# A change to a kernel

A Trainium2 kernel in raw Bass. Each change is traced through the code before it is run; then its result is given, and at the end why.

## The inputs

From the reference program:

~~~python
kernel_name = 'mk_seq_postln_d1_jaxref_r4_a902ff'
_drawn_inputs = setup_inputs
def setup_inputs(seed: int=0):
    np.random.seed(seed)
    _w = jnp.asarray
    def _L0_attn_setup():
        import jax, jax.numpy as jnp
        import numpy as np
        DIM = 256
        N_HEADS = 16
        HEAD_DIM = DIM // N_HEADS
        SCALE = HEAD_DIM ** (-0.5)
        key = jax.random.key(seed)
        k1, k2, k3 = jax.random.split(key, 3)
        x = jax.random.normal(k1, (4, 512, DIM), dtype=jnp.float32)
        w_qkv = jax.random.normal(k2, (DIM, 3 * DIM), dtype=jnp.float32) * DIM ** (-0.5)
        w_proj = jax.random.normal(k3, (DIM, DIM), dtype=jnp.float32) * DIM ** (-0.5)
        b_proj = jnp.zeros((DIM,), dtype=jnp.float32)
        return {'x': x, 'w_qkv': w_qkv, 'w_proj': w_proj, 'b_proj': b_proj}
    _L0_attn_in = _L0_attn_setup()
    def _L0_ffn_setup():
        import jax, jax.numpy as jnp
        import numpy as np
        B, C, D = (2, 512, 256)
        I = 512
        E, K = (8, 2)
        CF = 1.25
        key = jax.random.key(seed)
        k1, k2, k3, k4 = jax.random.split(key, 4)
        scale = 0.02
        return {'hidden_states': jax.random.normal(k1, (B, C, D), jnp.float32), 'Wg': jax.random.normal(k2, (E, D), jnp.float32) * scale, 'W1': jax.random.normal(k3, (E, D, 2 * I), jnp.float32) * scale, 'W2': jax.random.normal(k4, (E, I, D), jnp.float32) * scale}
    _L0_ffn_in = _L0_ffn_setup()
    _d = {'L0_attn_x': _L0_attn_in['x'], 'L0_attn_w_qkv': _L0_attn_in['w_qkv'], 'L0_attn_w_proj': _L0_attn_in['w_proj'], 'L0_attn_b_proj': _L0_attn_in['b_proj'], 'L0_ffn_Wg': _L0_ffn_in['Wg'], 'L0_ffn_W1': _L0_ffn_in['W1'], 'L0_ffn_W2': _L0_ffn_in['W2']}
    _x0 = _d['L0_attn_x']
    _d['L0_attn_x'] = jax.random.normal(jax.random.fold_in(jax.random.key(seed), 1), (32, 512, 256), dtype=_x0.dtype)
    del _x0
    return _d
def setup_inputs(seed=0):
    import zlib
    import numpy as np
    out = dict(_drawn_inputs(seed))
    spreads = {'L0_attn_b_proj': (0.0, 0.1)}
    factors = {'L0_ffn_Wg': 3.652, 'L0_ffn_W1': 3.188, 'L0_ffn_W2': 3.181}
    for name, (base, spread) in spreads.items():
        noise = np.random.default_rng([zlib.crc32(name.encode()), seed]).standard_normal(out[name].shape)
        drawn = base * np.exp(spread * noise) if base else spread * noise
        out[name] = jnp.asarray(drawn.astype(out[name].dtype))
    for name, factor in factors.items():
        out[name] = (out[name] * factor).astype(out[name].dtype)
    return out
~~~

## The kernel

This version passes the check below. Parts that the changes do not touch are left out, as marked.

~~~python
from contextlib import ExitStack
import concourse.bass as bass
from concourse import mybir
P = 128
TILES = 4
SEQ = P * TILES
DIM = 256
KT = DIM // P
HEADS = 16
HD = DIM // HEADS
GROUPS = 4
HG = HEADS // GROUPS
GP = HG * HD
TERMS = 3
STACK = TERMS * HD
AUG = 2
HALF = P // 2
PAIRS = HG // 2
UNITS = HG * TILES
ALL = GROUPS * UNITS
RING = 8
ROWS = 3
EXPERTS = 8
# ... lines 24 to 26 left out
SCALE = HD ** -0.5
EPS = 1e-5
ROW = DIM + 4
C_ID, C_DIFF, C_G1, C_E0 = DIM, DIM + 1, DIM + 2, DIM + 3
COL = 32
FAR = 1 << 20
F32 = mybir.dt.float32
F32R = mybir.dt.float32r
BF16 = mybir.dt.bfloat16
U32 = mybir.dt.uint32
ALU = mybir.AluOpType
ACT = mybir.ActivationFunctionType
# ... lines 39 to 58 stand in the diff
for c_, order_ in enumerate(ORDER):
    for step_ in order_:
        if isinstance(step_, int):
            STEPS.append(("pair", c_ // TILES, HG * (c_ % TILES) + step_))
        else:
            STEPS.append(("values" if step_ == "pv" else "round", c_, step_))
NAMES = [step_[2] for step_ in STEPS if step_[0] == "round"]
OFFSETS = {"xT": 1, "qk": 1, "v": 1, "turn": -1, "oT": -1, "proj": -1, "peak": 0,
# ... lines 67 to 73 stand in the diff
PIECES = [piece_ for n_ in NAMES for piece_ in pieces_of(n_)]
BY_DVE = [piece_ for piece_ in PIECES if piece_[0].rstrip("0123") in BY_DVE_KINDS]
BY_ACT = [piece_ for piece_ in PIECES if piece_ not in BY_DVE]
BANKS = 7
TURNS = []
for kind_, where_, which_ in STEPS:
    if kind_ == "pair":
        TURNS += [("rows", where_ * UNITS + which_), ("cols", where_ * UNITS + which_)]
    elif kind_ == "round":
        TURNS += [("round", piece_) for piece_ in pieces_of(which_)]
PLACE = {turn: i for i, turn in enumerate(TURNS)}
# ... lines 85 to 93 left out
def wait_emptied(engine, s_free, by_and_value):
    by, value = by_and_value
    wait(engine, s_free[by], value)
class Iteration:
    def __init__(self, pair, odd, n_seq, filling=False):
# ... lines 99 to 101 left out
        self.odd = odd % 2
        self.known = isinstance(pair, int)
        self.n_seq = n_seq
    def on(self, offset):
        return not self.known or 0 <= self.b + offset < self.n_seq
    def counted(self, last, shift, items, offset):
        total = 0
        for c in range(-1, self.b + shift + 1):
            for item in items:
                total += 0 <= c + offset(item) < self.n_seq
                if c == self.b + shift and item == last:
# ... lines 113 to 116 left out
    def emptied(self, name, shift=0, piece=-1):
        last = pieces_of(name)[piece]
        by = int(last in BY_DVE)
        return by, self.counted(last, shift, BY_DVE if by else BY_ACT, lambda piece: OFFSET[piece[0]])
    def pairs(self, offset):
        return (self.pair + (self.odd + offset) // 2) * 16 + 16
    def bank(self, turn):
        return (self.b * len(TURNS) + PLACE[turn]) % BANKS
    def before(self, turn):
        i, ago = PLACE[turn] - BANKS, 0
        while True:
            if i < 0:
                i, ago = i + len(TURNS), ago + 1
            kind, which = TURNS[i]
# ... lines 131 to 162 left out
def attention(nc, x, w_qkv, w_proj, b_proj, w_gate, x1_dram, table, stacks, probs, weights):
    n_seq = x.shape[0]
    cap = table.shape[0] // EXPERTS
    per = cap // SEQ
    assert cap % SEQ == 0 and per % 2 == 0 and per <= n_seq - 2
# ... lines 168 to 170 left out
    with ExitStack() as ctx:
        def sb(name, shape, dt=F32):
            return ctx.enter_context(nc.sbuf_tensor(name, shape, dt))
# ... lines 174 to 177 left out
        ps = [psum(f"ps{i}", [P, SEQ]) for i in range(BANKS)]
        ps_pv = psum("ps_pv", [P, SEQ])
        ident = sb("ident", [P, P])
        before = sb("before", [P, P], BF16)
# ... lines 182 to 184 left out
        w_in = sb("w_in", [P, KT, 3 * DIM])
        w_qk_hi = sb("w_qk_hi", [P, KT, 4, P], F32R)
        w_qk_lo = sb("w_qk_lo", [P, KT, 4, P], F32R)
        w_v_hi = sb("w_v_hi", [P, KT, DIM], F32R)
        w_v_lo = sb("w_v_lo", [P, KT, DIM], F32R)
        w_out = sb("w_out", [P, KT, DIM])
        bias = sb("bias", [P, DIM])
        gate_rows = sb("gate_rows", [EXPERTS, DIM])
        gate_t = sb("gate_t", [P, KT, COL])
        blank = sb("blank", [P, TILES, ROW])
        xs = [sb(f"xs{i}", [P, TILES, DIM]) for i in range(2)]
        xb = [sb(f"xb{i}", [P, TILES, DIM]) for i in range(2)]
        x_t = sb("x_t", [P, KT, SEQ])
        x_t_hi = sb("x_t_hi", [P, KT, SEQ], F32R)
        x_t_lo = sb("x_t_lo", [P, KT, SEQ], F32R)
        qk = [sb(f"qk{i}", [P, 2, SEQ]) for i in range(2)]
        v_part = sb("v_part", [P, SEQ])
        qk_hi = [sb(f"qk_hi{i}", [P, 4, SEQ], F32R) for i in range(2)]
        qk_lo = [sb(f"qk_lo{i}", [P, 4, SEQ], F32R) for i in range(2)]
        v = [sb(f"v{i}", [P, TILES, HEADS, HD + 1]) for i in range(2)]
        q_stack, k_stack = stacks[:GROUPS], stacks[GROUPS:]
        peak = [sb(f"peak{i}", [P, UNITS]) for i in range(2)]
# ... lines 207 to 214 stand in the diff
        stats = sb("stats", [P, TILES, 6])
        mv = sb("mv", [P, TILES, 2])
        var_eps = sb("var_eps", [P, TILES])
        rstd = sb("rstd", [P, TILES])
        row = [sb(f"row{i}", [P, TILES, ROW]) for i in range(2)]
        x1_t = sb("x1_t", [P, KT, SEQ])
        logit_t = sb("logit_t", [P, SEQ // 2])
        logit = sb("logit", [P, TILES, EXPERTS])
# ... lines 223 to 262 left out
        s_free = [sem("s_free_act"), sem("s_free_dve")]
        s_xhi, s_xlo = sem("s_xhi"), sem("s_xlo")
        s_hi, s_lo = sem("s_hi"), sem("s_lo")
        s_qk, s_v = sem("s_qk"), sem("s_v")
        s_rsum, s_o = sem("s_rsum"), sem("s_o")
# ... lines 268 to 283 left out
        def _(sp):
            sp.dma_start(xs[0][:].rearrange("p t c -> p (t c)"), x_rows[0]).then_inc(s_x[0], 16)
            sp.dma_start(w_in[:], w_qkv.rearrange("(k p) n -> p k n", p=P)).then_inc(s_weights, 16)
            sp.dma_start(w_out[:], w_proj.rearrange("(k p) n -> p k n", p=P)).then_inc(s_weights, 16)
            sp.dma_start(gate_rows[:], w_gate).then_inc(s_weights, 16)
            sp.dma_start(bias[:], b_proj.rearrange("(a n) -> a n", a=1).to_broadcast([P, DIM])).then_inc(s_weights, 16)
            sp.dma_start(xs[1][:].rearrange("p t c -> p (t c)"), x_rows[1]).then_inc(s_x[1], 16)
            def body(it):
                b = it.b
                for s in range(4):
                    g, off = (s + 1) % 4, 0 if s < 3 else 1
                    if it.on(off):
                        wait(sp, s_cols, (b + (off - 1)) * 64 + (UNITS * (g + 1)))
# ... lines 297 to 303 left out
                        for half_ in range(2):
                            part = slice(first + half_ * (GP // 2), first + (half_ + 1) * (GP // 2))
                            for r, (a, c) in enumerate([(hi, hi), (lo, hi), (hi, lo)]):
                                rows = slice(HALF * half_ + HD * r, HALF * half_ + HD * (r + 1))
                                sp.dma_start(q_stack[g][rows].bitcast(F32), a[part, m, :].bitcast(F32)).then_inc(s_stack[g], 16)
                                sp.dma_start(k_stack[g][rows].bitcast(F32), c[part, 2 + m, :].bitcast(F32)).then_inc(s_stack[g], 16)
                    g, off = (s - 1) % 4, 0 if s > 0 else -1
                    if it.on(off):
                        wait_emptied(sp, s_free, it.emptied(f"peak{g}"))
                        for half_ in range(2):
                            rows = slice(HALF * half_ + STACK, HALF * half_ + STACK + AUG)
                            sp.dma_start(q_stack[g][rows].bitcast(F32),
                                         peak_rows[g % 2][half_ * UNITS:(half_ + 1) * UNITS]).then_inc(s_aug[g], 16)
                    if s == 0 and it.on(-2):
                        wait(sp, s_x1, (b - 1) * TILES)
                        settle(sp, s_waited_sp)
                        sp.dma_start(x1_rows[b - 2], row[it.odd][:, :, 0:DIM]).then_inc(s_y, 16)
                    if s == 3 and it.on(2) and not (it.known and b < 0):
                        wait(sp, s_xb, b + 1)
                        settle(sp, s_waited_sp)
                        if it.on(0):
                            sp.wait_ge(s_full, it.full("xT", -1))
                            settle(sp, s_waited_sp)
                        sp.dma_start(xs[it.odd][:].rearrange("p t c -> p (t c)"), x_rows[b + 2]).then_inc(s_x[it.odd], 16)
                    if s == 3 and it.known and b == n_seq:
                        sp.wait_ge(s_pv, n_seq * UNITS)
# ... lines 330 to 340 left out
        def _(pool):
            pool.memset(ident[:], 0.0).then_inc(s_const, 1)
# ... lines 343 to 351 left out
            pool.affine_select(out=ident[:], in_=ident[:], compare_op=ALU.not_equal, fill=1.0, base=0,
# ... lines 353 to 357 left out
            for g in range(GROUPS):
                for half_ in range(2):
                    rows = slice(HALF * half_ + 32, HALF * half_ + HALF)
                    if g + half_ == 0:
                        pool.wait_ge(s_blank, 2)
                    else:
                        pool.wait_ge(s_pad, 2 * g + half_)
                    pool.memset(k_stack[g][rows].bitcast(F32), 1.0).then_inc(s_pad, 1)
            pool.wait_ge(s_pad, 2 * GROUPS)
# ... lines 367 to 372 stand in the diff
                        pool.tensor_copy(x_t_hi[:, n, :], x_t[:, n, :]).then_inc(s_xhi, 1)
                        pool.wait_ge(s_xhi, (b + 1) * KT + (n + 1))
                        pool.tensor_tensor(x_t_lo[:, n, :], x_t[:, n, :], x_t_hi[:, n, :].bitcast(F32),
# ... lines 376 to 381 stand in the diff
                        pool.tensor_copy(qk_hi[par][:, n, :], qk[n % 2][:, 0]).then_inc(s_hi, 1)
                        pool.wait_ge(s_hi, (b + 1) * 4 + (n + 1))
                        pool.tensor_tensor(qk_lo[par][:, n, :], qk[n % 2][:, 0], qk_hi[par][:, n, :].bitcast(F32),
                                           ALU.subtract).then_inc(s_lo, 1)
                if it.on(-2):
                    pool.wait_ge(s_slot, b - 1)
                    pool.wait_ge(s_fill, (b - 1) * (16 * EXPERTS) if it.filling else 16 * EXPERTS * per)
                    settle(pool, s_waited_pool)
                    for k in range(TOPK):
                        for t in range(TILES):
                            c = k * TILES + t
                            pool.indirect_dma_start(
                                table, bass.IndirectOffsetOnAxis(ap=slot[:, c:c + 1], axis=0), row[it.odd][:, t, :], None,
                                bounds_check=table.shape[0] - 1, oob_is_err=False).then_inc(s_scatter, 16)
                if it.on(-1):
                    pool.wait_ge(s_bn, 8 * b)
                    settle(pool, s_waited_pool)
                    pool.tensor_scalar(var_eps[:], mv[:, :, 1], EPS, None, ALU.add).then_inc(s_pool, 1)
                    pool.wait_ge(s_pool, 2 * b - 1)
                    pool.tensor_tensor(rstd[:], var_eps[:], half[:], ALU.pow).then_inc(s_pool, 1)
                    pool.wait_ge(s_pool, 2 * b)
                    wait(pool, s_scatter, (b - 2) * (16 * TOPK * TILES))
                    wait(pool, s_y, (b - 2) * 16)
                    settle(pool, s_waited_pool)
                    for t in range(0 if it.known and b == n_seq else TILES):
# ... lines 407 to 417 stand in the diff
                        wait_emptied(pool, s_free, it.emptied("proj1"))
                    pool.tensor_tensor(xb[(it.odd + 1) % 2][:], xs[1 - it.odd][:],
                                       bias[:].rearrange("p (a c) -> p a c", a=1).to_broadcast([P, TILES, DIM]),
                                       ALU.add).then_inc(s_xb, 1)
            iterations(pool, n_seq, body, per)
            pool.wait_ge(s_scatter, 16 * TOPK * TILES * n_seq)
        @block.tensor
        def _(pe):
            pe.wait_ge(s_weights, 64)
            pe.wait_ge(s_const, 8)
            for k in range(KT):
                last = pe.transpose(ps[0][:, k * EXPERTS:(k + 1) * EXPERTS], gate_rows[:, k * P:(k + 1) * P],
                                    ident[0:EXPERTS, 0:EXPERTS])
            last.then_inc(s_gate, 1)
# ... lines 432 to 434 left out
            def wait_bank(it, turn):
                kind, which, ago = it.before(turn)
                if kind == "rows":
                    wait(pe, s_max, (it.b - ago) * ALL + (which + 1))
                elif kind == "cols":
                    g, off = cols_of(which // UNITS)
                    wait(pe, s_exp, (it.b + (off - ago)) * ALL + (UNITS * g + which % UNITS + 1))
                elif kind == "round":
                    wait_emptied(pe, s_free, it.emptied(which[0], -ago, which[1]))
            def round_(it, name):
                b = it.b
                banks = [ps[it.bank(("round", piece))] for piece in pieces_of(name)]
                ps_m = banks[0]
                for piece in pieces_of(name):
                    wait_bank(it, ("round", piece))
                kind, n = name.rstrip("0123"), int(name[-1]) if name[-1].isdigit() else 0
                def result_of(earlier, shift=0):
                    wait_emptied(pe, s_free, it.emptied(earlier, shift))
                def turn_halves(tiles):
                    for i, tile in enumerate(tiles):
                        for a, bank in enumerate(banks):
                            part = slice(a * HALF, (a + 1) * HALF)
                            last = pe.transpose(bank[0:tile.shape[1], i * HALF:(i + 1) * HALF], tile[part],
                                                ident[part, part])
                    return last
                if kind == "peak":
                    pe.wait_ge(s_parts, (b + OFFSET[name]) * GROUPS + (n + 1))
                    last = pe.transpose(ps_m[0:2 * UNITS, 0:P], peak_parts[n % 2][:].bitcast(F32), ident[:])
                elif kind == "xT":
                    pe.wait_ge(s_x[1 - it.odd], it.pairs(1))
                    last = turn_halves([xs[1 - it.odd][:, t, k * P:(k + 1) * P] for k in range(KT) for t in range(TILES)])
                elif kind == "qk":
                    if n == 0:
                        pe.wait_ge(s_xlo, (b + 1) * KT + KT)
                    for k in range(KT):
                        for p, (w, tok) in enumerate([(w_qk_hi, x_t_hi), (w_qk_hi, x_t_lo), (w_qk_lo, x_t_hi)]):
                            for a, bank in enumerate(banks):
                                part = slice(a * HALF, (a + 1) * HALF)
                                last = pe.matmul(bank[:], w[part, k, n, :], tok[part, k, :], start=k + p == 0,
                                                 stop=(k, p) == (KT - 1, 2))
                elif kind == "v":
                    for t in range(2):
                        tok = slice((2 * n + t) * P, (2 * n + t + 1) * P)
                        for k in range(KT):
                            for p, (xt, w) in enumerate([(x_t_hi, w_v_hi), (x_t_hi, w_v_lo), (x_t_lo, w_v_hi)]):
                                for a, bank in enumerate(banks):
                                    part = slice(a * HALF, (a + 1) * HALF)
                                    last = pe.matmul(bank[:, t * DIM:(t + 1) * DIM], xt[part, k, tok], w[part, k, :],
# ... lines 483 to 489 stand in the diff
                elif kind == "proj":
                    if n == 0:
                        result_of("oT")
# ... lines 493 to 502 stand in the diff
                elif kind == "logit":
                    result_of("x1T")
                    for h in range(2):
                        for k in range(KT):
                            c = COL * (KT * h + k)
                            last = pe.matmul(ps_m[c:c + COL, 0:2 * P].rearrange("p (c q) -> p c q", c=2), gate_t[:, k, :],
                                             x1_t[:, k, :].rearrange("p (c h q) -> p h c q", c=2, h=2)[:, h],
                                             start=True, stop=True)
                elif kind == "logitT":
                    result_of("logit")
                    for c in range(2):
                        last = pe.transpose(ps_m[:, c * P:(c + 1) * P], logit_t[:, c * P:(c + 1) * P], ident[:])
                else:
                    pe.wait_ge(s_route, (b - 2) * ROUTE + COUNTED)
                    pe.matmul(ps_m[:, 0:EXPERTS], before[:], row_count[:], start=True, stop=False)
                    last = pe.matmul(ps_m[:, 0:EXPERTS], ones[:], carry[:], start=False, stop=True)
                last.then_inc(s_full, 1)
            def body(it):
                b = it.b
                def pair(s, j):
                    n = s * UNITS + j
                    if it.on(0):
# ... lines 525 to 528 left out
                        part = slice(HALF * half_, HALF * half_ + STACK)
                        pe.matmul(ps[it.bank(("rows", n))][:], q_stack[s][part, h, t * P:(t + 1) * P],
                                  k_stack[s][part, h, :], start=True, stop=True).then_inc(s_rows, 1)
                    g, off = cols_of(s)
                    if it.on(off):
# ... lines 534 to 536 left out
                        t, h, half_ = j // HG, j % HG // 2, j % 2
                        part = slice(HALF * half_, HALF * half_ + STACK + AUG)
                        pe.matmul(ps[it.bank(("cols", n))][:], k_stack[g][part, h, t * P:(t + 1) * P],
                                  q_stack[g][part, h, :], start=True, stop=True).then_inc(s_cols, 1)
                def values(c):
# ... lines 542 to 544 left out
                    if it.on(off):
                        if t == 0:
                            wait(pe, s_pvout, (b + off) * GROUPS + g)
                            if g == 0:
                                pe.wait_ge(s_v, (b + off) * 2 + 2)
                        pe.wait_ge(s_exp, (b + off) * 64 + (16 * g + HG * (t + 1)))
                        par = (it.odd + off) % 2
                        for h in range(HG):
                            last = pe.matmul(ps_pv[32 * h:32 * h + HD + 1, :], v[par][:, t, HG * g + h, :],
                                             probs[:, (HG * t + h) % RING, :], start=t == 0, stop=t == TILES - 1)
                        last.then_inc(s_pv, 1)
                for kind, where, which in STEPS:
                    if kind == "pair":
                        pair(where, which)
                    elif kind == "values":
                        values(where)
                    elif it.on(OFFSET[which]):
                        round_(it, which)
            iterations(pe, n_seq, body)
        @block.scalar
        def _(act):
            def body(it):
                b = it.b
                def copy_out(out, in_):
                    act.copy(out, in_).then_inc(s_free[0], 1)
                def by_half(x_t, a):
                    return x_t[:].rearrange("p k (t a q) -> p a (k t) q", a=2, q=HALF)[:, a]
                def empty(name):
                    banks = [ps[it.bank(("round", piece))] for piece in pieces_of(name)]
# ... lines 574 to 580 left out
                    elif kind == "xT":
                        wait(act, s_xlo, b * KT + KT)
                    elif kind == "v":
                        wait(act, s_v, (b + 1) * 2 + n)
                    elif kind == "qk":
                        wait(act, s_lo, (b + 1) * 4 + (n - 1))
                    elif kind == "turn":
                        wait(act, s_o, (b + OFFSET[name]) * GROUPS + n)
                    act.wait_ge(s_full, it.full(name))
                    if kind == "peak":
                        copy_out(peak_rows[n % 2][:], banks[0][0:2 * UNITS, 0:P])
                    elif kind == "qk":
                        for a in range(2):
                            copy_out(qk[n % 2][:, a], banks[a][:])
                    elif kind == "v":
                        copy_out(v[(it.odd + 1) % 2][:, 2 * n:2 * n + 2, :, 0:HD],
                                 banks[0][:].rearrange("p (t h d) -> p t h d", t=2, h=HEADS))
# ... lines 598 to 610 stand in the diff
                        if j % HG == 0:
                            wait(act, s_pv, (b + off) * 16 + (4 * g + j // HG - 1))
                        act.wait_ge(s_cols, (b + off) * 64 + (16 * g + j + 1))
                        act.activation(probs[:, j % RING, :], ps[it.bank(("cols", s * UNITS + j))][:], ACT.Exp,
                                       scale=SCALE).then_inc(s_exp, 1)
                def values_out(s):
                    g, off = cols_of(s - 1) if s else (1, -1)
                    if it.on(off):
                        act.wait_ge(s_pv, (b + off) * 16 + (4 * g + 4))
                        before_ = {0: ("turn0", -1), 1: ("turn1", 0), 2: ("turn2", 0), 3: ("turn3", 0)}[s]
                        if (b + off) * 4 + g > 0:
                            act.wait_ge(s_full, it.full(*before_))
                        act.copy(pv[:], ps_pv[:]).then_inc(s_pvout, 1)
                for kind, where, which in STEPS:
                    if kind == "pair":
                        exponential(where, which)
                        if where == 2 and which == 4 and it.on(-2):
                            act.wait_ge(s_route, (b - 2) * ROUTE + LED)
                            act.activation(e_lead[:], lead[:], ACT.Exp).then_inc(s_lead, 1)
                    elif kind == "round":
                        if pieces_of(which)[0] in BY_ACT and it.on(OFFSET[which]):
                            empty(which)
                    elif where % TILES == 0:
                        values_out(where // TILES)
# ... lines 635 to 640 left out
        def _(dve):
            dve.memset(gate_t[:], 0.0).then_inc(s_zero, 1)
            dve.wait_ge(s_weights, 64)
            def split_weights(part):
                for m in range(4):
                    for g in range(2):
                        for k in range(KT):
                            raw = w_in[:, k, m * P + g * GP:m * P + (g + 1) * GP].rearrange("p (h a r) -> p a r h",
                                                                                            h=PAIRS, a=2)
                            cols = slice(g * GP, (g + 1) * GP)
                            part(*[w[:, k, m, cols].rearrange("p (a r h) -> p a r h", a=2, h=PAIRS)
                                   for w in (w_qk_hi, w_qk_lo)], raw)
                return part(w_v_hi[:], w_v_lo[:], w_in[:, :, 2 * DIM:])
# ... lines 654 to 659 left out
            dve.tensor_copy(gate_t[:, :, 0:EXPERTS],
                            ps[0][:, 0:KT * EXPERTS].rearrange("p (k e) -> p k e", k=KT)).then_inc(s_gate, 1)
            for i in range(2):
                dve.memset(v[i][:, :, :, HD:HD + 1], 1.0)
            dve.memset(ps_pv[:], 0.0)
            dve.memset(carry[:], 0.0)
            dve.memset(count[:, 0, :], 0.0).then_inc(s_zero, 1)
            def body(it):
                b = it.b
                def full(name):
                    dve.wait_ge(s_full, it.full(name))
# ... lines 671 to 687 stand in the diff
                    bank = it.bank(("round", (f"proj{n}", 0)))
# ... lines 689 to 700 stand in the diff
                        dve.bn_stats(stats[:, t, :], y[:, t, :]).then_inc(s_bn, 1)
                def aggregates(n):
                    dve.wait_ge(s_bn, (b - 1) * 8 + (4 * n + 2))
                    settle(dve, s_waited_dve)
                    for t in (2 * n, 2 * n + 1):
                        dve.bn_aggr(mv[:, t, :], stats[:, t, :]).then_inc(s_bn, 1)
# ... lines 707 to 712 left out
                def route_top():
                    full("logitT")
                    bank = it.bank(("round", ("logitT", 0)))
                    halves = ps[bank][:, 0:2 * P].rearrange("p (t k e) -> p t e k", t=TILES, k=KT)
                    dve.tensor_reduce(logit[:], halves[:, :, 0:EXPERTS, :], AX.X, ALU.add).then_inc(s_free[1], 1)
                    wait_emptied(dve, s_free, it.emptied("logitT"))
                    settle(dve, s_waited_dve)
                    for t in range(TILES):
                        link(dve.max(top[:, t, :], logit[:, t, :]))
                def route_experts():
                    linked()
                    settle(dve, s_waited_dve)
                    for t in range(TILES):
                        link(dve.max_index(top_i[:, t, :], top[:, t, :], logit[:, t, :]))
                def route_chosen():
                    linked()
                    link(dve.tensor_copy(chosen[:], top_i[:, :, 0:TOPK].rearrange("p t k -> p k t")))
                def route_hot():
                    linked()
                    link(dve.tensor_tensor(
                        hot[:], number[:].rearrange("p (a e) -> p a e", a=1).to_broadcast([P, TOPK * TILES, EXPERTS]),
                        chosen[:].rearrange("p k (t a) -> p (k t) a", a=1).to_broadcast([P, TOPK * TILES, EXPERTS]),
                        ALU.is_equal))
                def route_both():
                    linked()
                    link(dve.tensor_tensor(both[:], hot[:, 0:TILES, :], hot[:, TILES:, :], ALU.add))
                def route_count(t):
                    linked()
                    link(dve.tensor_tensor(count[:, t, :], count[:, t - 1, :], both[:, t - 1, :], ALU.add))
                def route_total():
                    linked()
                    link(dve.tensor_tensor(row_count[:], count[:, TILES - 1, :], both[:, TILES - 1, :], ALU.add))
                    link(dve.tensor_tensor(lead[:], top[:, :, 1], top[:, :, 0], ALU.subtract))
                def route_place():
                    full("place")
                    bank = it.bank(("round", ("place", 0)))
                    base = ps[bank][:, 0:EXPERTS].rearrange("p (a e) -> p a e", a=1).to_broadcast([P, TILES, EXPERTS])
                    dve.tensor_tensor(pos_all[:], count[:], base, ALU.add).then_inc(s_free[1], 1)
                    link(dve.tensor_tensor(carry[:], carry[:], row_count[:], ALU.add))
                def route_own():
                    wait_emptied(dve, s_free, it.emptied("place"))
                    for k in range(TOPK):
                        link(dve.tensor_tensor(hot_pos[:, k * TILES:(k + 1) * TILES, :],
                                               hot[:, k * TILES:(k + 1) * TILES, :], pos_all[:], ALU.mult))
                def route_pos():
                    linked()
                    link(dve.tensor_reduce(pos[:], hot_pos[:], AX.X, ALU.add))
                def route_slots():
                    linked()
                    link(dve.tensor_scalar(over[:], pos[:], float(cap), float(FAR), ALU.is_ge, ALU.mult))
                    link(dve.scalar_tensor_tensor(slot_f[:], chosen[:].rearrange("p k t -> p (k t)"), float(cap),
                                                  pos[:], ALU.mult, ALU.add))
                def route_sum():
# ... lines 766 to 768 left out
                    link(dve.tensor_tensor(slot[:], slot_f[:], over[:], ALU.add))
                def route_gates(n):
                    if n == 0:
                        dve.wait_ge(s_lead, b - 1)
                        link(dve.tensor_scalar(e_sum[:], e_lead[:], 1.0, None, ALU.add))
                        return
                    linked()
                    if n == 1:
                        link(dve.reciprocal(g0[:], e_sum[:]))
                    elif n == 2:
                        link(dve.tensor_tensor(row[it.odd][:, :, C_G1], e_lead[:], g0[:], ALU.mult))
                    else:
                        link(dve.tensor_tensor(row[it.odd][:, :, C_DIFF], g0[:], row[it.odd][:, :, C_G1], ALU.subtract))
                        dve.tensor_copy(row[it.odd][:, :, C_E0], chosen[:, 0, :])
# ... lines 783 to 796 stand in the diff
                        dve.wait_ge(s_rows, b * ALL + (n + 1))
                        if j == 0:
                            wait(dve, s_parts, b * GROUPS + (s - 1))
                        half_, h, t = rows_unit(j)
                        u = (half_ * PAIRS + h) * TILES + t
                        dve.tensor_reduce(peak[s % 2][:, u:u + 1], ps[it.bank(("rows", n))][:], AX.X, ALU.max,
                                          negate=True).then_inc(s_max, 1)
                def peaks(s, part):
                    g, off = (s - 1) % 4, 0 if s > 0 else -1
                    if it.on(off):
                        parts = peak_parts[g % 2][:].rearrange("p (a r u) -> p a r u", a=2, r=AUG)
                        heads = peak[g % 2][:].rearrange("p (a u) -> p a u", a=2)
                        if part == 0:
                            if (b + off, g) >= (0, 2):
                                dve.wait_ge(s_full, it.full(f"peak{(g - 2) % 4}", -1 if g in (0, 3) else 0))
                            dve.wait_ge(s_max, b * ALL + s * UNITS)
# ... lines 813 to 815 left out
                            dve.tensor_tensor(parts[:, :, 1], heads, parts[:, :, 0].bitcast(F32),
                                              ALU.subtract).then_inc(s_parts, 1)
                for kind, where, which in STEPS:
                    if kind == "pair":
                        if (where, which) in route and it.on(-2):
                            route[where, which][0](*route[where, which][1:])
# ... lines 822 to 828 stand in the diff
                    elif kind == "round" and it.on(OFFSET[which]):
                        if which.startswith("proj"):
                            project(int(which[-1]))
                        elif which == "logitT":
                            route_top()
                        elif which == "place":
                            route_place()
                if it.known and b == n_seq:
# ... lines 837 to 839 left out
                    for t in range(TILES):
                        dve.tensor_scalar(row[1 - it.odd][:, t, 0:DIM], y[:, t, :], mv[:, t, 0:1], rstd[:, t:t + 1],
                                          ALU.subtract, ALU.mult).then_inc(s_x1, 1)
            iterations(dve, n_seq, body)
            for i, (raw_w, hi, lo) in enumerate(weights.pieces(0)):
                dve.wait_ge(s_whi, i + 1)
                dve.tensor_tensor(lo, raw_w, hi.bitcast(F32), ALU.subtract).then_inc(s_wlo, 1)
def experts(nc, table, weights, x1_dram):
    cap = table.shape[0] // EXPERTS
    per = cap // SEQ
    n_chunks = EXPERTS * per
    n_tokens = x1_dram.shape[0]
    assert cap % SEQ == 0 and per % 2 == 0 and EXPERTS % 2 == 0 and EXPERTS > 4 and per > 2
    WIDTH = DIM // QUARTERS
    chunk_x = table[:, 0:DIM].rearrange("(n b j) (a c) -> n a j b c", b=SEQ // BLOCK, j=BLOCK, a=QUARTERS)
    chunk_meta = table[:, DIM:ROW].rearrange("(n t p) c -> n p t c", p=P, t=TILES)
    with ExitStack() as ctx:
        def sb(name, shape, dt=F32):
            return ctx.enter_context(nc.sbuf_tensor(name, shape, dt))
# ... lines 859 to 862 left out
        ps_hid = [psum(f"ps_hid{i}", [P, 2, SEQ]) for i in range(2)]
        ps_out = psum("ps_out", [P, TILES, DIM])
        quarters = [sb(f"quarters{i}", [P, SEQ // BLOCK, WIDTH]) for i in range(2)]
        meta_rows = [sb(f"meta_rows{i}", [P, TILES, ROW - DIM]) for i in range(2)]
        turned = sb("turned", [P, KT, SEQ])
        x_hi = [sb(f"x_hi{i}", [P, KT, SEQ], F32R) for i in range(2)]
        x_lo = [sb(f"x_lo{i}", [P, KT, SEQ], F32R) for i in range(2)]
        w1_hi, w1_lo, w2_hi, w2_lo = weights.w1_hi, weights.w1_lo, weights.w2_hi, weights.w2_lo
        act_in = [sb(f"act_in{i}", [P, SEQ]) for i in range(2)]
        hid = [sb(f"hid{i}", [P, SEQ]) for i in range(2)]
        h_hi = [sb(f"h_hi{i}", [P, FT, SEQ], F32R) for i in range(2)]
        h_lo = [sb(f"h_lo{i}", [P, FT, SEQ], F32R) for i in range(2)]
        out = [sb(f"out{i}", [P, TILES, DIM]) for i in range(2)]
# ... lines 876 to 885 left out
        s_xlo = sem("s_xlo")
# ... lines 887 to 946 left out
        def _(pool):
            def add_out(buf, n):
# ... lines 949 to 951 left out
                for t in range(TILES):
                    pool.indirect_dma_start(
                        x1_dram, bass.IndirectOffsetOnAxis(ap=token[buf][:, t:t + 1], axis=0), out[buf][:, t, :], None,
                        bounds_check=n_tokens - 1, oob_is_err=False, compute_op=ALU.add).then_inc(s_add, 16)
# ... lines 956 to 969 left out
        def _(pe):
            def hidden(c, f):
                wait(pe, s_mul, c.n * FT + (f - 1))
                for part in range(2):
                    cols = slice(part * FF + f * P, part * FF + (f + 1) * P)
                    i = 0
                    for k in range(KT):
                        for w, xx in ((w1_hi, x_hi), (w1_lo, x_hi), (w1_hi, x_lo)):
                            last = pe.matmul(ps_hid[f % 2][:, part, :], w[c.par][k][:, cols], xx[c.odd][:, k, :],
                                             start=i == 0, stop=i == 3 * KT - 1)
                            i += 1
                last.then_inc(s_hid, 1)
            def output(par, buf, n):
                wait(pe, s_scaled, n * TILES)
                pe.wait_ge(s_hlo, n * FT + FT)
                for t in range(TILES):
                    i = 0
                    for f in range(FT):
                        for hh, w in ((h_hi, w2_hi), (h_hi, w2_lo), (h_lo, w2_hi)):
                            last = pe.matmul(ps_out[:, t, :], hh[buf][:, f, t * P:(t + 1) * P], w[par][:, f, :],
                                             start=i == 0, stop=i == 3 * FT - 1)
                            i += 1
                last.then_inc(s_out, 1)
            def body(k):
                if k.lead and not k.odd:
                    wait(pe, s_w, k.e * W_PIECES)
                pe.wait_ge(s_xlo, k.n * KT + KT)
# ... lines 997 to 1042 left out
        def _(dve):
            dve.memset(expert_no[:], -1.0).then_inc(s_eno, 1)
            def turn(buf, n, loads):
                dve.wait_ge(s_rows[buf], loads)
                wait(dve, s_xlo, n * KT)
# ... lines 1048 to 1050 left out
            def low_x(buf, n):
                for k in range(KT):
                    dve.wait_ge(s_xhi, n * KT + (k + 1))
                    dve.tensor_tensor(x_lo[buf][:, k, :], turned[:, k, :], x_hi[buf][:, k, :].bitcast(F32),
                                      ALU.subtract).then_inc(s_xlo, 1)
            def product(c, f):
                dve.wait_ge(s_gelu, c.n * FT + (f + 1))
                wait(dve, s_hlo, c.n * FT + (f - 1))
                dve.tensor_tensor(hid[f % 2][:], ps_hid[f % 2][:, 1, :], act_in[f % 2][:],
                                  ALU.mult).then_inc(s_mul, 1)
# ... lines 1061 to 1064 left out
            def meta(c):
                if c.lead and not c.odd:
                    dve.wait_ge(s_eno, c.e + 1)
                    dve.tensor_scalar(expert_no[:], expert_no[:], 1.0, None, ALU.add).then_inc(s_eno, 1)
# ... lines 1069 to 1072 left out
                dve.scalar_tensor_tensor(gate_part[:], r[:, :, C_E0 - DIM], expert_no[:, 0:1], r[:, :, C_DIFF - DIM],
                                         ALU.is_equal, ALU.mult).then_inc(s_gp, 1)
                dve.wait_ge(s_gp, c.n + 1)
                dve.tensor_tensor(gate[c.odd][:], gate_part[:], r[:, :, C_G1 - DIM], ALU.add)
                dve.tensor_copy(token[c.odd][:], r[:].bitcast(U32)[:, :, C_ID - DIM]).then_inc(s_meta, 1)
# ... lines 1078 to 1093 left out
def final_norm(nc, y_dram, out_dram):
# ... lines 1095 to 1098 left out
    with ExitStack() as ctx:
        def sb(name, shape, dt=F32):
            return ctx.enter_context(nc.sbuf_tensor(name, shape, dt))
# ... lines 1102 to 1144 left out
        def _(pool):
            pool.memset(half[:], -0.5).then_inc(s_half, 1)
            pool.wait_ge(s_half, 1)
            def body(i, r, q):
# ... lines 1149 to 1151 left out
                pool.tensor_scalar(var_eps[r][:], mv[r][:, :, 1], EPS, None, ALU.add).then_inc(s_eps, 1)
# ... lines 1153 to 1156 left out
        def _(dve):
            def statistics(i, r, q):
# ... lines 1159 to 1165 left out
            def normalise(i, r, q):
                dve.wait_ge(s_rstd, i + 1)
                wait(dve, s_store[r], q * 16)
                for t in range(TILES):
                    dve.tensor_scalar(z[r][:, t, :], y[r][:, t, :], mv[r][:, t, 0:1], rstd[r][:, t:t + 1],
                                      ALU.subtract, ALU.mult).then_inc(s_norm, 1)
# ... lines 1172 to 1211 left out
~~~

## The check

Each version is built for the chip and then run in the instruction-level simulator with its race detector on. The run must end, and the outputs must be finite and agree with the reference within bounds. A version can fail by a data race, a semaphore race, a deadlock, NaN or inf, wrong values, a read of memory that it has not written, or a refusal by the build. The simulator fills memory that was never written with NaN and refuses most reads of bytes that still belong to an earlier tile.

## Change 1, to the kernel above

~~~diff
--- before.py
+++ after.py
@@ -39,20 +39,20 @@
 AX = mybir.AxisListType
 ORDER = [
     [0, 1, "xT", 2, 3, "pv"],
-    [0, 1, "turn1", 2, 3, "peak3", "pv"],
     [0, 1, "x1T", 2, 3, "pv"],
-    [0, 1, 2, 3, "logit", "pv"],
-    [0, 1, "qk0", 2, 3, "logitT", "pv"],
-    [0, 1, "turn2", 2, 3, "peak0", "pv"],
+    [0, 1, "turn1", "peak3", 2, 3, "pv"],
+    [0, 1, "v0", 2, 3, "pv"],
+    [0, 1, "qk0", 2, 3, "logit", "pv"],
+    [0, 1, "logitT", "peak0", 2, 3, "pv"],
+    [0, 1, "turn2", 2, 3, "pv"],
     [0, 1, "qk1", 2, 3, "pv"],
     [0, 1, "qk2", 2, 3, "pv"],
     [0, 1, "qk3", 2, 3, "place", "pv"],
-    [0, 1, "turn3", 2, 3, "peak1", "pv"],
+    [0, 1, "turn3", "peak1", 2, 3, "pv"],
     [0, 1, "oT", 2, 3, "pv"],
     [0, 1, "proj0", 2, 3, "pv"],
     [0, 1, "proj1", 2, 3, "pv"],
-    [0, 1, "turn0", 2, 3, "peak2", "pv"],
-    [0, 1, "v0", 2, 3, "pv"],
+    [0, 1, "turn0", "peak2", 2, 3, "pv"],
     [0, 1, "v1", 2, 3, "pv"],
 ]
 STEPS = []
@@ -67,7 +67,7 @@
            "x1T": -2, "logit": -2, "logitT": -2, "place": -2}
 OFFSET = {n: OFFSETS[n.rstrip("0123")] for n in NAMES}
 OFFSET["turn0"], OFFSET["peak3"] = 0, -1
-HALVED = ("xT", "x1T", "oT", "turn", "qk", "v", "proj")
+HALVED = ("xT", "x1T", "oT", "qk", "v")
 BY_DVE_KINDS = ("proj", "place", "logitT")
 def pieces_of(name):
     return [(name, i) for i in range(2 if name.rstrip("0123") in HALVED else 1)]
@@ -207,8 +207,8 @@
         peak_parts = [sb(f"peak_parts{i}", [P, 2 * UNITS], F32R) for i in range(2)]
         peak_rows = [sb(f"peak_rows{i}", [2 * UNITS, P]) for i in range(2)]
         pv = sb("pv", [P, SEQ])
-        pv_t = sb("pv_t", [P, 2, TILES * HALF])
-        rsum = sb("rsum", [P, 2, UNITS // 2])
+        pv_t = sb("pv_t", [P, SEQ])
+        rsum = sb("rsum", [P, UNITS])
         o = sb("o", [P, TILES, DIM])
         o_t = sb("o_t", [P, KT, SEQ])
         y = sb("y", [P, TILES, DIM])
@@ -367,6 +367,11 @@
             pool.wait_ge(s_weights, 64)
             def body(it):
                 b = it.b
+                def add_values(n):
+                    wait_emptied(pool, s_free, it.emptied(f"v{n}"))
+                    values = v[(it.odd + 1) % 2][:, 2 * n:2 * n + 2, :, 0:HD]
+                    pool.tensor_tensor(values, values, v_part[:].rearrange("p (t h d) -> p t h d", t=2, h=HEADS),
+                                       ALU.add).then_inc(s_v, 1)
                 if it.on(1):
                     for n in range(KT):
                         wait_emptied(pool, s_free, it.emptied("xT"))
@@ -376,6 +381,8 @@
                                            ALU.subtract).then_inc(s_xlo, 1)
                     par = (it.odd + 1) % 2
                     for n in range(4):
+                        if n == 1:
+                            add_values(0)
                         wait_emptied(pool, s_free, it.emptied(f"qk{n}"))
                         pool.tensor_tensor(qk[n % 2][:, 0], qk[n % 2][:, 0], qk[n % 2][:, 1], ALU.add).then_inc(s_qk, 1)
                         pool.wait_ge(s_qk, (b + 1) * 4 + (n + 1))
@@ -407,11 +414,7 @@
                         pool.tensor_scalar(row[1 - it.odd][:, t, 0:DIM], y[:, t, :], mv[:, t, 0:1], rstd[:, t:t + 1],
                                            ALU.subtract, ALU.mult).then_inc(s_x1, 1)
                 if it.on(1):
-                    for n in range(2):
-                        wait_emptied(pool, s_free, it.emptied(f"v{n}"))
-                        values = v[(it.odd + 1) % 2][:, 2 * n:2 * n + 2, :, 0:HD]
-                        pool.tensor_tensor(values, values, v_part[:].rearrange("p (t h d) -> p t h d", t=2, h=HEADS),
-                                           ALU.add).then_inc(s_v, 1)
+                    add_values(1)
                 if it.on(1):
                     pool.wait_ge(s_x[1 - it.odd], it.pairs(1))
                     if it.on(-1):
@@ -483,7 +486,8 @@
                                                      start=k + p == 0, stop=(k, p) == (KT - 1, 2))
                 elif kind == "turn":
                     pe.wait_ge(s_pvout, (b + OFFSET[name]) * GROUPS + (n + 1))
-                    last = turn_halves([pv[:, t * P:(t + 1) * P] for t in range(TILES)])
+                    for t in range(TILES):
+                        last = pe.transpose(ps_m[:, t * P:(t + 1) * P], pv[:, t * P:(t + 1) * P], ident[:])
                 elif kind == "oT":
                     pe.wait_ge(s_o, (b + OFFSET["oT"]) * GROUPS + GROUPS)
                     last = turn_halves([o[:, t, k * P:(k + 1) * P] for k in range(KT) for t in range(TILES)])
@@ -493,10 +497,8 @@
                     for t in range(2):
                         tok = slice((2 * n + t) * P, (2 * n + t + 1) * P)
                         for k in range(KT):
-                            for a, bank in enumerate(banks):
-                                part = slice(a * HALF, (a + 1) * HALF)
-                                last = pe.matmul(bank[:, t * DIM:(t + 1) * DIM], o_t[part, k, tok], w_out[part, k, :],
-                                                 start=k == 0, stop=k == KT - 1)
+                            last = pe.matmul(ps_m[:, t * DIM:(t + 1) * DIM], o_t[:, k, tok], w_out[:, k, :],
+                                             start=k == 0, stop=k == KT - 1)
                 elif kind == "x1T":
                     pe.wait_ge(s_x1, (b - 1) * TILES)
                     last = turn_halves([row[it.odd][:, t, k * P:(k + 1) * P] for k in range(KT) for t in range(TILES)])
@@ -598,13 +600,12 @@
                         copy_out(v_part[:], banks[1][:])
                     elif kind == "logit":
                         copy_out(logit_t[:], banks[0][:, 0:2 * P])
+                    elif kind == "turn":
+                        copy_out(pv_t[:], banks[0][:])
                     else:
                         for a in range(2):
-                            if kind == "turn":
-                                copy_out(pv_t[:, a], banks[a][:, 0:TILES * HALF])
-                            else:
-                                copy_out(by_half({"xT": x_t, "x1T": x1_t, "oT": o_t}[kind], a),
-                                         banks[a][:].rearrange("p (i q) -> p i q", q=HALF))
+                            copy_out(by_half({"xT": x_t, "x1T": x1_t, "oT": o_t}[kind], a),
+                                     banks[a][:].rearrange("p (i q) -> p i q", q=HALF))
                 def exponential(s, j):
                     g, off = cols_of(s)
                     if it.on(off):
@@ -671,17 +672,13 @@
                 def turn(name, g):
                     beta = b + OFFSET[name]
                     dve.wait_ge(s_free[0], it.emptied(name)[1])
-                    sums = pv_t[:].rearrange("p a (u d) -> p a u d", d=32)
-                    dve.reciprocal(rsum[:], sums[:, :, :, HD]).then_inc(s_rsum, 1)
+                    dve.reciprocal(rsum[:], pv_t[:].rearrange("p (u d) -> p u d", d=32)[:, :, HD]).then_inc(s_rsum, 1)
                     dve.wait_ge(s_rsum, beta * GROUPS + (g + 1))
-                    for a in range(2):
-                        part = slice(g * GP + a * (GP // 2), g * GP + (a + 1) * (GP // 2))
-                        last = dve.tensor_tensor(
-                            o[:, :, part].rearrange("p t (h d) -> p t h d", h=2),
-                            pv_t[:, a].rearrange("p (t h d) -> p t h d", t=TILES, h=2)[:, :, :, 0:HD],
-                            rsum[:, a].rearrange("p (t h e) -> p t h e", t=TILES, e=1).to_broadcast([P, TILES, 2, HD]),
-                            ALU.mult)
-                    last.then_inc(s_o, 1)
+                    dve.tensor_tensor(
+                        o[:, :, g * GP:(g + 1) * GP].rearrange("p t (h d) -> p t h d", h=HG),
+                        pv_t[:].rearrange("p (t h d) -> p t h d", t=TILES, h=HG)[:, :, :, 0:HD],
+                        rsum[:].rearrange("p (t h a) -> p t h a", t=TILES, a=1).to_broadcast([P, TILES, HG, HD]),
+                        ALU.mult).then_inc(s_o, 1)
                 def project(n):
                     beta = b - 1
                     full(f"proj{n}")
@@ -689,12 +686,8 @@
                     tt = slice(2 * n, 2 * n + 2)
                     if n == 0:
                         wait(dve, s_x1, beta * TILES)
-                    other = it.bank(("round", (f"proj{n}", 1)))
                     dve.tensor_tensor(y[:, tt, :], ps[bank][:].rearrange("p (t c) -> p t c", t=2),
                                       xb[(it.odd + 1) % 2][:, tt, :], ALU.add).then_inc(s_free[1], 1)
-                    wait_emptied(dve, s_free, it.emptied(f"proj{n}", 0, 0))
-                    dve.tensor_tensor(y[:, tt, :], ps[other][:].rearrange("p (t c) -> p t c", t=2),
-                                      y[:, tt, :], ALU.add).then_inc(s_free[1], 1)
                 def statistics(n):
                     wait_emptied(dve, s_free, it.emptied(f"proj{n}"))
                     for t in (2 * n, 2 * n + 1):
@@ -783,14 +776,13 @@
                         link(dve.tensor_copy(row[it.odd][:].bitcast(U32)[:, :, C_ID], token[:]))
                         linked()
                         dve.tensor_scalar(token[:], token[:], float(SEQ), None, ALU.add).then_inc(s_slot, 1)
-                norm = {(3, 2): (statistics, 0), (3, 3): (aggregates, 0),
-                        (3, 6): (statistics, 1), (3, 7): (aggregates, 1)}
-                route = {(1, 6): (route_experts,), (1, 7): (route_chosen,), (1, 9): (route_hot,),
-                         (1, 10): (route_both,), (1, 11): (route_count, 1), (1, 13): (route_count, 2),
-                         (1, 14): (route_count, 3), (1, 15): (route_total,),
-                         (2, 6): (route_own,), (2, 7): (route_pos,), (2, 9): (route_slots,), (2, 10): (route_sum,),
-                         (2, 11): (route_gates, 0), (2, 13): (route_gates, 1), (2, 14): (route_gates, 2),
-                         (2, 15): (route_gates, 3)}
+                norm = {(3, 4): (statistics, 0), (3, 5): (aggregates, 0),
+                        (3, 8): (statistics, 1), (3, 9): (aggregates, 1)}
+                route = {(1, 9): (route_experts,), (1, 10): (route_chosen,), (1, 11): (route_hot,),
+                         (1, 12): (route_both,), (1, 13): (route_count, 1), (1, 14): (route_count, 2),
+                         (1, 15): (route_count, 3), (2, 1): (route_total,), (2, 9): (route_own,), (2, 10): (route_pos,),
+                         (2, 11): (route_slots,), (2, 12): (route_sum,), (2, 13): (route_gates, 0),
+                         (2, 14): (route_gates, 1), (2, 15): (route_gates, 2), (3, 1): (route_gates, 3)}
                 def reduction(s, j):
                     if it.on(0):
                         n = s * UNITS + j
@@ -822,7 +814,7 @@
                         reduction(where, which)
                         if which in (1, 2):
                             peaks(where, which - 1)
-                        if which == 7 and it.on(-1 if where < 3 else 0):
+                        if which == 11 and it.on(-1 if where < 3 else 0):
                             turn(f"turn{(where + 1) % 4}", (where + 1) % 4)
                         if (where, which) in norm and it.on(-1):
                             norm[where, which][0](norm[where, which][1])
~~~

### Trace

1. The diff, hunk by hunk.
 - ORDER: the round slots move. v0 goes from c=14 to c=3, qk0 stays at c=4, and x1T, turns, peaks, logit and logitT shift. TURNS, PLACE and bank numbers follow.
 - HALVED: turn and proj drop to one piece, so one bank and one emptying each.
 - SBUF: `pv_t` [P, SEQ] and `rsum` [P, UNITS], the same bytes in flat form.
 - Pool: `add_values(n)`. n=0 moves between qk0 and qk1, n=1 stays late. It touches `v`, `v_part`, `s_v`.
 - PE turn: four full 128-row transposes into one bank. PE proj: K=128 matmuls into one bank.
 - ACT: one `pv_t` copy, with `s_free[0]` up once.
 - DVE turn: one reciprocal and one product. DVE project: one add, `s_free[1]` up once.
 - DVE `norm` and `route` slots move, and `turn` moves from which==7 to which==11.

2. Bank bookkeeping. Pieces per iteration are xT 2, x1T 2, oT 2, qk 8, v 4, turn 4, proj 2, peak 4, logit 1, logitT 1, place 1, which is 31. With 128 pair turns, `len(TURNS)` is 159. `bank` uses (b*159 + PLACE) % 7 and `before` steps back 7 with a carry in `ago`; `PIECES` and `BY_ACT` are derived from the same NAMES. The counts adjust themselves.

3. Turn, single piece. Is `pv_t` laid out as DVE expects? PE writes tile t at columns 128t from `pv[:, t*P:(t+1)*P]`, whose partitions are 32h+d. The result is [token, (t, h, 32)]. DVE reads `(t h d)` with t=4, h=4, d=32, taking 0:HD and column HD for the sum. That matches 512 columns. `rsum` is 16 wide, equal to TILES*HG. For s=2, turn3 is emptied at c=10, after j=9, and DVE takes it at which==11. c=2, 6 and 14 have the same alignment. It closes.

4. Proj. proj0 at c=12 stands after j=1 of s=3, with `statistics` at (3,4); proj1 at c=13 stands after j=5, with (3,8). `o_t[:, k, tok]` and `w_out[:, k, :]` both span 128 partitions, and the output is 256 columns at t*256. The accumulation group for t=0 ends before the t=1 start, so clearing bits harms nothing. Each piece has one DVE increment, matching one entry in BY_DVE. It closes.

5. Routing. logitT is at c=5 (after j=5 of s=1), and route_experts follows at (1,9). route_total is at (2,1), before place at c=9 (after j=7 of s=2) and before ACT's `LED` wait at (2,4). route_own at (2,9) follows place. The order of the chain is unchanged.

6. v0 before qk0 on PE. Which wait makes x_t_hi and x_t_lo ready for v0? The qk branch has `if n == 0: pe.wait_ge(s_xlo, (b + 1) * KT + KT)`. The v branch goes straight from `elif kind == "v":` to `for t in range(2):` and its matmuls on `xt[part, k, tok]`. The old order had qk0 at c=4 ahead of v0 at c=14, so qk0's wait covered v0. The new order has v0 at c=3 and qk0 at c=4.

7. The first trip, b=-1. Offsets 0, -1 and -2 are off, so pairs, x1T, turn1 and peak3 issue nothing on PE. PE runs xT (waiting for `s_x`), then v0. Could `wait_bank` stand in for the missing wait? The first v0 piece follows rows/cols of j=12 and j=13, so seven turns back is a pair turn, and the second piece's is a pair turn too. Those wait on `s_max` or `s_exp`, counts that at b=-1 concern no executed work. Neither count concerns Pool's x_t_hi/x_t_lo writes for sequence b+1. The lines left out before the PE body stand ahead of xT and cannot wait for a split of xT's own result.

8. Pool's side at b=-1. It waits `it.emptied("xT")`, which needs PE's transposes and then ACT's two copies. Then it writes `x_t_hi[:, n, :]` (`s_xhi`) and `x_t_lo[:, n, :]` (`s_xlo`). PE issues the v0 matmuls directly behind the transposes, so nothing orders Pool's write against PE's read of the same bytes. The first v0 matmul also reads `x_t_hi` before any write has happened. The engines are independent and order only by semaphores, as the Trainium skill's big-picture page states.

9. Does the reverse direction hold later? At b=0, Pool overwrites x_t_hi for sequence 1 after xT, while PE's v0 for sequence 1 starts at c=3. Pair waits on `s_stack`, `s_max` or `s_exp` can delay PE, but they carry no count from the new x split. The fault repeats every iteration.

10. The lifetime of `v`. v0 of iteration b fills `v[(it.odd + 1) % 2]`. The values for sequence b-1 read `par = (it.odd + off) % 2`, which for off=-1 is the same buffer. `values_out(s)` with `before_` shows group 2 of b-1 leaving at c=4 and group 3 of b-1 at c=8. At b=1, v0 is emptied by ACT at c=3. Group 3 of sequence 0 can only start after `wait(pe, s_pvout, (b + off) * GROUPS + g)`, meaning after ACT's c=4 copy. So group 3, tiles 0 and 1, reads sequence 2's values from `v[0]`. Pool's `add_values(0)` also writes those bytes after qk0's low part, and PE waits for `s_v` only when g==0, so that write races with PE's reads too.

11. Could an unseen ACT line before the v copy rescue step 10? A wait there for group 3 of b-1 would need PE to start group 3, which needs ACT's later c=4 copy. That would be a cycle, not a repair. ACT's last printed `s_pv` wait by c=3 is (b-1)*16+10, covering only group 2 tiles 0 and 1.

12. Peaks. peak0 at c=5 stands after j=5, and `peaks(1, 0/1)` run at which 1 and 2, before it. peak1 and peak2 follow the same form. It closes.

13. Weighing. Step 8 is met first, at b=-1, and no printed semaphore covers it. Pool's x_t_hi write should land while the 48 v0 matmuls over both halves are in progress. The unordered pair is then seen before anything is carried through ACT to an output. The same missing wait could instead be reported as an unwritten read or NaN. Step 10 is a second, certain fault from b=1, by race and by wrong data. The forecast is a data race on `x_t_hi`/`x_t_lo` between Pool and PE.

Verdict before the run: it fails with a data race (chance of passing: 3 in 100).

### Result

The version read memory that it had not written, or went out of bounds.

~~~text
RuntimeError: Attempt to read data for sbuf tensor x_t_hi (id: 36) accessed memory that's uninitialized
~~~

## Trying a fix

Step 8 found it: x_t_hi (id: 36) is read by v0, now ahead of qk0's s_xlo wait. Step 10 rules out an added wait alone. Slot c=10 follows qk0's wait and ACT's c=8 s_pv wait; Pool's add_values(0) must then follow the qk loop.

~~~diff
--- before.py
+++ after.py
@@ -42,5 +42,5 @@
     [0, 1, "x1T", 2, 3, "pv"],
     [0, 1, "turn1", "peak3", 2, 3, "pv"],
-    [0, 1, "v0", 2, 3, "pv"],
+    [0, 1, 2, 3, "pv"],
     [0, 1, "qk0", 2, 3, "logit", "pv"],
     [0, 1, "logitT", "peak0", 2, 3, "pv"],
@@ -49,5 +49,5 @@
     [0, 1, "qk2", 2, 3, "pv"],
     [0, 1, "qk3", 2, 3, "place", "pv"],
-    [0, 1, "turn3", "peak1", 2, 3, "pv"],
+    [0, 1, "turn3", "peak1", 2, 3, "v0", "pv"],
     [0, 1, "oT", 2, 3, "pv"],
     [0, 1, "proj0", 2, 3, "pv"],
@@ -382,6 +382,4 @@
                     par = (it.odd + 1) % 2
                     for n in range(4):
-                        if n == 1:
-                            add_values(0)
                         wait_emptied(pool, s_free, it.emptied(f"qk{n}"))
                         pool.tensor_tensor(qk[n % 2][:, 0], qk[n % 2][:, 0], qk[n % 2][:, 1], ALU.add).then_inc(s_qk, 1)
@@ -391,4 +389,5 @@
                         pool.tensor_tensor(qk_lo[par][:, n, :], qk[n % 2][:, 0], qk_hi[par][:, n, :].bitcast(F32),
                                            ALU.subtract).then_inc(s_lo, 1)
+                    add_values(0)
                 if it.on(-2):
                     pool.wait_ge(s_slot, b - 1)
~~~

PE reaches v0 after qk0's s_xlo wait, and ACT overwrites v only after group 3 of sequence b-1 has finished. Pool completes all four qk splits before waiting for v0, so ACT's s_lo waits cannot form a cycle; v1 still follows s_v. Bank turns and counts derive from ORDER. The main risk is another lifetime affected by the moved turns, logit or routing, especially in left-out lines. Chance of passing: 82 in 100.

The patched version passed the check.

The run confirms that the order holds together in the simulator; it was not run on a chip. The patch cures the unwritten read and the `v` overwrite of step 10, though no run tested that overwrite alone. It gives up v0 at c=3 and the early `add_values(0)`. "must then follow the qk loop" is false: by the printed `s_lo` waits it need only leave its place before qk1.

## Why change 1 failed

The check's rule decides the case: here the matmul's read of unwritten memory is refused, and at b=-1 that read comes before any conflicting Pool write. Before change 1, qk0's wait stood ahead of v0 in PE's program. It also covers the high parts, because Pool waits on `s_xhi` before each low part.

A chip would be harmed: the Trainium skill's architecture page says engines synchronize only through semaphores, so PE could multiply stale SBUF contents.

The trace in hindsight. Steps 6 to 8 found the missing wait; step 13 ranked it wrongly. It assumed that "Pool's x_t_hi write should land while the 48 v0 matmuls over both halves are in progress" and that the race would be seen first. Step 8 had already written that the first matmul reads "before any write has happened". Two ACT copies stand between PE's transposes and Pool's first write, while nothing printed holds PE, so the read comes first.

The 48 is also wrong: 2 tiles, 2 k, 3 terms and 2 halves give 24.

The second fault, step 10's overwrite of `v`, follows from the printed code, with the groups of `cols_of`, whose lines are left out, inferred from `values_out` and the turns; no run showed it. The patched version does not have it: v0 stands at c=10, and at c=8 ACT's `values_out(2)` waits for `s_pv` to reach `(b - 1) * 16 + 16`, the end of group 3 of the earlier sequence.

To carry over. When a reordered program moves a consumer ahead of the step that held the only wait for its operand, give it its own wait or keep it behind that step. At the first trip, ask which of the two unordered accesses the run reaches first: where it is the read, and nothing has written the bytes, this check can report an unwritten read before any race.
